# A change to a kernel

A Trainium2 kernel in Tile for eight cores. Each change is traced through the code before it is run; then its result is given, and at the end why.

## The inputs

From the reference program:

~~~python
kernel_name = 'mk_prb_d1_jaxref_r8_18aa20'
~~~

The reference program's inputs, by name, type and shape, before any split over the cores:

~~~text
L0_attn_x: bfloat16 [2, 1024, 256]
L0_attn_wq_down: bfloat16 [256, 192]
L0_attn_wq_nope: bfloat16 [192, 2048]
L0_attn_wq_rope: bfloat16 [192, 1024]
L0_attn_wkv_down: bfloat16 [256, 64]
L0_attn_wv_up: bfloat16 [64, 3072]
L0_attn_wk_nope: bfloat16 [64, 2048]
L0_attn_wk_rope: bfloat16 [64, 1024]
L0_attn_wo: bfloat16 [3072, 256]
L0_ffn_gate_w: bfloat16 [32, 256]
L0_ffn_w_gate_proj: bfloat16 [32, 96, 256]
L0_ffn_w_up_proj: bfloat16 [32, 96, 256]
L0_ffn_w_down_proj: bfloat16 [32, 256, 96]
~~~

## The kernel

This version passes the check below.

~~~python
import numpy as np
import ml_dtypes
import concourse.bass as bass
import concourse.tile as tile
from concourse import mybir
from concourse.kernels.custom_comms.mesh import tile_mesh_allgather_device, tile_mesh_alltoall_device
BF = mybir.dt.bfloat16
F32 = mybir.dt.float32
ACT = mybir.ActivationFunctionType
ALU = mybir.AluOpType
AX = mybir.AxisListType
ET = mybir.EngineType
G4 = ("core_b", "hbm")
CORES = [list(range(8))]
def input_shard_spec():
    return {
        "L0_attn_x": ("core_a", None, None),
        "L0_attn_wq_nope": (None, G4),
        "L0_attn_wq_rope": (None, G4),
        "L0_attn_wv_up": (None, G4),
        "L0_attn_wk_nope": (None, G4),
        "L0_attn_wk_rope": (None, G4),
        "L0_attn_wo": (G4, None),
        "L0_ffn_w_gate_proj": (G4, None, None),
        "L0_ffn_w_up_proj": (G4, None, None),
        "L0_ffn_w_down_proj": (G4, None, None),
    }
def _tables():
    inv = 1.0 / 10000.0 ** (np.arange(0, 64, 2, dtype=np.float32) / np.float32(64))
    fr = np.outer(np.arange(1024, dtype=np.float32), inv).astype(np.float32)
    c = np.cos(fr).T
    s = np.sin(fr).T
    cos = np.concatenate([c, c, c, c], 0)
    sin = np.concatenate([-s, s, -s, s], 0)
    return cos.astype(ml_dtypes.bfloat16), sin.astype(ml_dtypes.bfloat16)
def _consts():
    k = np.zeros((128, 160), np.float32)
    k[:, 0:128] = np.eye(128)
    for r in range(8):
        for p in range(16):
            k[r * 16 + p, 128 + (r // 4) * 16 + p] = 1.0
    return k.astype(ml_dtypes.bfloat16)
def kernel(tc, ins, outs):
    nc = tc.nc
    out = outs[0]
    x = ins["L0_attn_x"]
    SCALE = 1.0 / 192.0**0.5
    RLO, RHI = 1e-30, 1e25
    cos_np, sin_np = _tables()
    cos_d = nc.inline_tensor(cos_np, name="ropecos")
    sin_d = nc.inline_tensor(sin_np, name="ropesin")
    k_d = nc.inline_tensor(_consts(), name="kconsts")
    with (
        tc.tile_pool(name="cst", bufs=1) as cp,
        tc.tile_pool(name="wrk", bufs=3) as wp,
        tc.tile_pool(name="pss", bufs=2, space=bass.MemoryType.PSUM) as psS,
        tc.tile_pool(name="psa", bufs=2, space=bass.MemoryType.PSUM) as psA,
        tc.tile_pool(name="psb", bufs=2, space=bass.MemoryType.PSUM) as psB,
        nc.allow_non_contiguous_dma(reason="weight layouts"),
    ):
        def big():
            return psS.tile([128, 1024], F32, name="s")
        def pa(dt=F32):
            return psA.tile([128, 512 if dt == F32 else 1024], dt, name="a")
        def pb(dt=F32):
            return psB.tile([128, 512 if dt == F32 else 1024], dt, name="b")
        xs = cp.tile([128, 8, 256], BF, name="xs")
        xv = x[0].rearrange("(j p) c -> p j c", p=128)
        nc.sync.dma_start(out=xs[:, 0:4, :], in_=xv[:, 0:4, :])
        nc.sync.dma_start(out=xs[:, 4:8, :], in_=xv[:, 4:8, :])
        kc = cp.tile([128, 160], BF, name="kc")
        nc.scalar.dma_start(out=kc[:], in_=k_d[:, :])
        ident = kc[:, 0:128]
        sel = kc[:, 128:160]
        wqd = cp.tile([128, 2, 192], BF, name="wqd")
        nc.scalar.dma_start(out=wqd[:], in_=ins["L0_attn_wq_down"].rearrange("(h c) r -> c h r", c=128))
        wkn = cp.tile([64, 512], BF, name="wkn")
        nc.sync.dma_start(out=wkn[:], in_=ins["L0_attn_wk_nope"][:, :])
        wqn = cp.tile([96, 2, 512], BF, name="wqn")
        nc.scalar.dma_start(out=wqn[:], in_=ins["L0_attn_wq_nope"].rearrange("(h r) n -> r h n", r=96))
        gw = cp.tile([32, 256], BF, name="gw")
        nc.scalar.dma_start(out=gw[:], in_=ins["L0_ffn_gate_w"][:, :])
        wg = cp.tile([128, 6, 256], BF, name="wg")
        wu = cp.tile([128, 6, 256], BF, name="wu")
        nc.sync.dma_start(out=wg[:], in_=ins["L0_ffn_w_gate_proj"].rearrange("e i c -> (e i) c").rearrange("(p k) c -> p k c", k=6))
        wqr = cp.tile([96, 2, 256], BF, name="wqr")
        nc.sync.dma_start(out=wqr[:], in_=ins["L0_attn_wq_rope"].rearrange("(h r) n -> r h n", r=96))
        wkvd = cp.tile([128, 2, 2, 64], BF, name="wkvd")
        nc.sync.dma_start(out=wkvd[:, :, 0, :], in_=ins["L0_attn_wkv_down"].rearrange("(h c) r -> c h r", c=128))
        wkr = cp.tile([128, 256], BF, name="wkr")
        for lo in (0, 64):
            nc.gpsimd.dma_start(out=wkr[lo:lo + 64, :], in_=ins["L0_attn_wk_rope"][:, :])
        nc.sync.dma_start(out=wu[:], in_=ins["L0_ffn_w_up_proj"].rearrange("e i c -> (e i) c").rearrange("(p k) c -> p k c", k=6))
        cosT = cp.tile([128, 1024], BF, name="cosT")
        sinT = cp.tile([128, 1024], BF, name="sinT")
        nc.sync.dma_start(out=cosT[:], in_=cos_d[:, :])
        nc.sync.dma_start(out=sinT[:], in_=sin_d[:, :])
        wd = cp.tile([128, 2, 8, 96], BF, name="wd")
        for hh in range(2):
            nc.sync.dma_start(out=wd[:, hh, :, :], in_=ins["L0_ffn_w_down_proj"][:, hh * 128:(hh + 1) * 128, :].rearrange("e c i -> c e i"))
        wvu = cp.tile([64, 768], BF, name="wvu")
        nc.gpsimd.dma_start(out=wvu[:], in_=ins["L0_attn_wv_up"][:, :])
        wo = cp.tile([96, 8, 256], BF, name="wo")
        nc.sync.dma_start(out=wo[:], in_=ins["L0_attn_wo"].rearrange("(n d) c -> d n c", d=96))
        mhalf = cp.tile([128, 8], F32, name="mhalf")
        nc.gpsimd.memset(mhalf[:], -0.5)
        va = cp.tile([128, 8, 65], BF, name="va")
        nc.gpsimd.memset(va[:, :, 64:65], 1.0)
        pid = nc.vector.partition_id()
        loc0 = nc.vector.snap((pid % 4) * 8)
        st = cp.tile([128, 8, 6], F32, name="st")
        mv = cp.tile([128, 8, 2], F32, name="mv")
        rstd = cp.tile([128, 8], F32, name="rstd")
        nbias = cp.tile([128, 8], F32, name="nbias")
        xn = cp.tile([128, 8, 256], BF, name="xn")
        xnT = cp.tile([128, 2, 1024], BF, name="xnT")
        wqdT = cp.tile([96, 2, 256], BF, name="wqdT")
        gwT = cp.tile([128, 2, 32], BF, name="gwT")
        wknT = cp.tile([128, 4, 64], BF, name="wknT")
        chT = cp.tile([128, 4, 256], BF, name="chT")
        bq = cp.tile([128, 2, 2, 2, 64], BF, name="bq")
        wqrP = cp.tile([128, 2, 256], BF, name="wqrP")
        wkrP = cp.tile([128, 4, 2, 32], BF, name="wkrP")
        wgT = cp.tile([128, 2, 6, 2, 128], BF, name="wgT")
        wgTf = wgT[:].rearrange("p a b k e -> p (a b k) e")
        wdT = cp.tile([128, 6, 256], BF, name="wdT")
        wvT = cp.tile([96, 2, 4, 64], BF, name="wvT")
        wvo = cp.tile([128, 2, 256], BF, name="wvo")
        latT = cp.tile([128, 1024], BF, name="latT")
        KT = cp.tile([128, 4, 1024], BF, name="KT")
        QT = cp.tile([128, 4, 1024], BF, name="QT")
        hT = cp.tile([128, 6, 1024], BF, name="hT")
        wexp = cp.tile([128, 1024], BF, name="wexp")
        vcopy = lambda o, i: nc.vector.tensor_copy(out=o, in_=i)
        acopy = lambda o, i: nc.scalar.copy(o, i)
        with tc.manual_schedule(engines={ET.PE, ET.Activation, ET.Pool, ET.DVE}):
            def bn(j):
                nc.vector.bn_stats(out=st[:, j, :], in_=xs[:, j, :])
            def ag(j):
                nc.vector.bn_aggr(out=mv[:, j, :], in_=st[:, j, :])
            def rs_(hf):
                sl = slice(4 * hf, 4 * hf + 4)
                nc.vector.tensor_scalar(rstd[:, sl], mv[:, sl, 1], 1e-5, None, ALU.add)
                nc.gpsimd.tensor_tensor(out=rstd[:, sl], in0=rstd[:, sl], in1=mhalf[:, sl], op=ALU.pow)
            def xn_(hf):
                for j in range(4 * hf, 4 * hf + 4):
                    nc.vector.tensor_scalar(xn[:, j, :], xs[:, j, :], mv[:, j, 0:1], rstd[:, j:j + 1], ALU.subtract, ALU.mult)
            def xtrans(hf, ev):
                pt = pa(BF)
                for ch in range(2):
                    for jj in range(4):
                        nc.tensor.transpose(pt[:, ch * 512 + jj * 128: ch * 512 + (jj + 1) * 128], xn[:, 4 * hf + jj, ch * 128:(ch + 1) * 128], ident)
                ev(xnT[:, :, hf * 512:(hf + 1) * 512], pt[:].rearrange("p (a b) -> p a b", a=2))
            blocks = [(w, ch, k) for w in range(2) for k in range(6) for ch in range(2)]
            def wtrans(n0, ev):
                pt = pb(BF)
                for n in range(8):
                    w, ch, k = blocks[n0 + n]
                    nc.tensor.transpose(pt[:, n * 128:(n + 1) * 128], (wg, wu)[w][:, k, ch * 128:(ch + 1) * 128], ident)
                ev(wgTf[:, n0:n0 + 8, :], pt[:].rearrange("p (a b) -> p a b", a=8))
            def wdtrans(k0, nk, ev):
                pt = pb(BF)
                for k in range(nk):
                    for hh in range(2):
                        nc.tensor.transpose(pt[:, k * 256 + hh * 128:k * 256 + (hh + 1) * 128], wd[:, hh, :, :].rearrange("p e (i k) -> p (e i) k", k=6)[:, :, k0 + k], ident)
                ev(wdT[:, k0:k0 + nk, :], pt[:, 0:nk * 256].rearrange("p (a b) -> p a b", a=nk))
            junk = cp.tile([128, 512], BF, name="junk")
            nc.vector.memset(junk[:], 0.0)
            pj = big()
            for i in range(9):
                nc.tensor.matmul(pj[:, 0:512], junk[:, 0:128], junk[:], start=True, stop=True)
            bn(0)
            for j in range(1, 8):
                bn(j)
                ag(j - 1)
                if j == 4:
                    rs_(0)
            ag(7)
            rs_(1)
            xn_(0)
            xn_(1)
            nc.gpsimd.tensor_copy(out=wkvd[:, :, 1, :], in_=wkvd[:, :, 0, :])
            for j in range(2):
                wv_ = wkr[:].rearrange("p (h f j) -> p h f j", h=4, j=2)[:, :, :, j]
                nc.gpsimd.tensor_copy(out=wkrP[:, :, j, :], in_=wv_)
            ptw = pb(BF)
            for ch in range(2):
                for q in range(2):
                    nc.tensor.transpose(ptw[0:96, (q * 2 + ch) * 128:(q * 2 + ch + 1) * 128], wqd[:, ch, q * 96:(q + 1) * 96], ident)
            acopy(wqdT[:].rearrange("p a b -> p (a b)"), ptw[0:96, 0:512])
            ptn = pa(BF)
            for h in range(4):
                nc.tensor.transpose(ptn[:, h * 64: (h + 1) * 64], wkn[:, h * 128:(h + 1) * 128], ident[0:64, 0:64])
            acopy(wknT[:].rearrange("p a b -> p (a b)"), ptn[:, 0:256])
            for i in range(4):
                nc.tensor.matmul(pj[:, 0:512], junk[:, 0:128], junk[:], start=True, stop=True)
            pc = big()
            for h in range(4):
                for q in range(2):
                    nc.tensor.matmul(pc[:, h * 256:(h + 1) * 256], wqn[:, q, h * 128:(h + 1) * 128], wqdT[:, q, :], start=q == 0, stop=q == 1)
            acopy(chT[:], pc[:].rearrange("p (a b) -> p a b", a=4))
            w0 = []
            wtrans(0, lambda o, i: w0.append((o, i)))
            ptg = psS.tile([128, 2048], BF, name="s")
            for ch in range(2):
                nc.tensor.transpose(ptg[:, ch * 32: ch * 32 + 32], gw[:, ch * 128:(ch + 1) * 128], ident[0:32, 0:32])
            vcopy(gwT[:].rearrange("p a b -> p (a b)"), ptg[:, 0:64])
            xtrans(0, acopy)
            pr = pb()
            for ch in range(2):
                for q in range(2):
                    nc.tensor.matmul(pr[:, ch * 256:(ch + 1) * 256], wqdT[:, q, ch * 128:(ch + 1) * 128], wqr[:, q, :], start=q == 0, stop=q == 1)
            xtrans(1, vcopy)
            for j in range(2):
                acopy(wqrP[:].rearrange("p a (h j f) -> p (a h) j f", h=4, j=2)[:, :, j, :],
                      pr[:].rearrange("p (ah f j) -> p ah f j", ah=8, j=2)[:, :, :, j])
            acopy(*w0[0])
        with tc.manual_schedule(engines={ET.SP}):
            pb_ = pa()
            for h in range(4):
                for ch in range(2):
                    o = ch * 256 + (h // 2) * 128 + (1 - h % 2) * 64
                    nc.tensor.matmul(pb_[:, o:o + 64], chT[:, h, ch * 128:(ch + 1) * 128], wknT[:, h, :], start=True, stop=True)
            def unit(u):
                J, k = 1 - u // 6, u % 6
                js = slice(J * 512, (J + 1) * 512)
                pg = pa()
                pu = pb()
                for ch in range(2):
                    nc.tensor.matmul(pg[:], wgT[:, 0, k, ch, :], xnT[:, ch, js], start=ch == 0, stop=ch == 1)
                for ch in range(2):
                    nc.tensor.matmul(pu[:], wgT[:, 1, k, ch, :], xnT[:, ch, js], start=ch == 0, stop=ch == 1)
                th = wp.tile([128, 512], F32, name="th", bufs=3)
                sg = wp.tile([128, 512], BF, name="sg", bufs=3)
                uw = wp.tile([128, 512], BF, name="uw", bufs=8)
                nc.scalar.activation(th[:], pg[:], ACT.Tanh, scale=0.5)
                nc.vector.scalar_tensor_tensor(out=sg[:], in0=th[:], scalar=1.0, in1=pg[:], op0=ALU.add, op1=ALU.mult)
                nc.vector.tensor_tensor(out=uw[:], in0=pu[:], in1=sg[:], op=ALU.mult)
                (nc.vector if u > 9 or u < 1 or u % 2 else nc.gpsimd).tensor_tensor(out=hT[:, k, js], in0=uw[:], in1=wexp[:, js], op=ALU.mult)
            ropes = {}
            def rope_start(which, pair, t2eng=None):
                pp = big()
                for J in range(2):
                    o = pp[:, J * 512:(J + 1) * 512]
                    if which == "k":
                        nc.tensor.matmul(o, wkrP[J * 64:J * 64 + 64, 2 * pair:2 * pair + 2, :, :].rearrange("p a b c -> p (a b c)"), latT[J * 64:J * 64 + 64, J * 512:(J + 1) * 512], start=True, stop=True)
                    else:
                        for ch in range(2):
                            nc.tensor.matmul(o, wqrP[:, ch, pair * 128:(pair + 1) * 128], xnT[:, ch, J * 512:(J + 1) * 512], start=ch == 0, stop=ch == 1)
                raw = wp.tile([128, 1024], BF, name="raw")
                acopy(raw[:], pp[:])
                sw = wp.tile([128, 1024], BF, name="sw")
                for a in range(4):
                    b = a ^ 1
                    (nc.gpsimd if a > 1 and which == "q" and pair == 0 else nc.sync).dma_start(out=sw[b * 32:(b + 1) * 32, :], in_=raw[a * 32:(a + 1) * 32, :])
                t2 = wp.tile([128, 1024], BF, name="t2")
                ropes[which, pair] = (raw, sw, t2)
            def rope_t2(which, pair, eng):
                raw, sw, t2 = ropes[which, pair]
                eng.tensor_tensor(out=t2[:], in0=sw[:], in1=sinT[:], op=ALU.mult)
            def rope_mul(which, pair, eng=None):
                raw, sw, t2 = ropes[which, pair]
                t1 = wp.tile([128, 1024], BF, name="t1", bufs=4)
                (eng or nc.gpsimd).tensor_tensor(out=t1[:], in0=raw[:], in1=cosT[:], op=ALU.mult)
                ropes[which, pair] = (t1, sw, t2)
            def rope_end(which, pair):
                dst = KT if which == "k" else QT
                t1, sw, t2 = ropes[which, pair]
                for q in range(2):
                    s = slice(q * 64, (q + 1) * 64)
                    nc.vector.tensor_tensor(out=dst[s, 2 * pair + q, :], in0=t1[s, :], in1=t2[s, :], op=ALU.add)
            def qabs(pair):
                pp = big()
                for J in range(2):
                    for ch in range(2):
                        nc.tensor.matmul(pp[:, J * 512:(J + 1) * 512], bq[:, ch, pair, :, :].rearrange("p a b -> p (a b)"), xnT[:, ch, J * 512:(J + 1) * 512], start=ch == 0, stop=ch == 1)
                acopy(QT[64:128, 2 * pair, :], pp[64:128, :])
                (vcopy if pair else acopy)(QT[0:64, 2 * pair + 1, :], pp[0:64, :])
            rope_start("q", 0)
            pk = big()
            pl = pa()
            for J in range(2):
                for ch in range(2):
                    nc.tensor.matmul(pk[:, J * 512:(J + 1) * 512], wkvd[:, ch, :, :].rearrange("p a b -> p (a b)"), xnT[:, ch, J * 512:(J + 1) * 512], start=ch == 0, stop=ch == 1)
            for j in range(8):
                for ch in range(2):
                    nc.tensor.matmul(pl[:, j * 32:(j + 1) * 32], xnT[:, ch, j * 128:(j + 1) * 128], gwT[:, ch, :], start=ch == 0, stop=ch == 1)
            lg = cp.tile([128, 8, 32], F32, name="lg")
            vcopy(lg[:].rearrange("p a b -> p (a b)"), pl[:, 0:256])
            acopy(latT[:], pk[:])
            acopy(bq[:].rearrange("p a b c d -> p (a b c d)"), pb_[:])
            rope_start("k", 0)
            for lo in (0, 64):
                hh = KT[lo:lo + 64, :, :].rearrange("p (a b) t -> p a b t", b=2)[:, :, 1 - lo // 64, :]
                nc.gpsimd.dma_start(out=hh, in_=latT[lo:lo + 64, :].unsqueeze(1).broadcast_to([64, 2, 1024]))
            top = cp.tile([128, 8, 8], F32, name="top")
            for j in range(8):
                nc.vector.max(out=top[:, j, :], in_=lg[:, j, :])
            lgl = cp.tile([128, 8, 8], F32, name="lgl")
            vcopy(lgl[:], lg[:, :, bass.ds(loc0, 8)])
            dt_ = cp.tile([128, 8, 16], F32, name="dt_")
            mx = top[:, :, 0:1].broadcast_to([128, 8, 8])
            nc.vector.tensor_tensor(out=dt_[:, :, 0:8], in0=top[:], in1=mx, op=ALU.subtract)
            nc.vector.tensor_tensor(out=dt_[:, :, 8:16], in0=lgl[:], in1=mx, op=ALU.subtract)
            ex = cp.tile([128, 8, 16], F32, name="ex")
            nc.scalar.activation(ex[:], dt_[:], ACT.Exp)
            rope_mul("q", 0)
            rope_mul("k", 0)
            qabs(0)
            msk = cp.tile([128, 8, 8], F32, name="msk")
            nc.vector.tensor_tensor(out=msk[:], in0=lgl[:], in1=top[:, :, 7:8].broadcast_to([128, 8, 8]), op=ALU.is_ge)
            sm = cp.tile([128, 8], F32, name="sm")
            nc.vector.tensor_reduce(out=sm[:], in_=ex[:, :, 0:8], axis=AX.X, op=ALU.add)
            nc.vector.tensor_tensor(out=msk[:], in0=msk[:], in1=ex[:, :, 8:16], op=ALU.mult)
            nc.vector.reciprocal(out=sm[:], in_=sm[:])
            nc.vector.scalar_tensor_tensor(out=msk[:], in0=msk[:], scalar=0.5, in1=sm[:].unsqueeze(2).broadcast_to([128, 8, 8]), op0=ALU.mult, op1=ALU.mult)
            wrep = cp.tile([128, 64, 16], BF, name="wrep")
            vcopy(wrep[:], msk[:].rearrange("p a b -> p (a b)").unsqueeze(2).broadcast_to([128, 64, 16]))
            wtrans(8, acopy)
            wtrans(16, acopy)
            rope_t2("q", 0, nc.vector)
            rope_end("q", 0)
            rope_t2("k", 0, nc.vector)
            rope_end("k", 0)
            pv = pa(BF)
            for i in range(8):
                nc.tensor.transpose(pv[:, i * 64:(i + 1) * 64], latT[0:64, i * 128:(i + 1) * 128], ident[0:64, 0:64])
            acopy(va[:, :, 0:64], pv[:, 0:512].rearrange("p (a b) -> p a b", a=8))
            pt = pa(BF)
            for j in range(8):
                nc.tensor.transpose(pt[:, j * 128:(j + 1) * 128], wrep[:, j * 8:(j + 1) * 8, :].rearrange("p a b -> p (a b)"), ident)
            vcopy(wexp[:], pt[:])
            groups = {
                "B": [[(0, 0), (1, 256), (2, 512), (3, 768)]],
                "J": [[(0, 0), (1, 512)], [(2, 0), (3, 512)], [(4, 0), (5, 512), (7, 896)], [(6, 0)]],
            }
            T0 = {"A": 0, "B": 256, "J": 512}
            TN = {"A": 2, "B": 2, "J": 4}
            loc = {}
            pcs = {}
            ctxn = {}
            cT = {}
            po = {}
            part = {}
            rsall = cp.tile([128, 32], F32, name="rsall")
            rscol = {"J": 0, "B": 16, "A": 24}
            def mask(P, off):
                nc.gpsimd.affine_select(out=P[:, off:off + 128], in_=P[:, off:off + 128], pattern=[[1, 128]], compare_op=ALU.is_ge, fill=0.0, base=0, channel_multiplier=-1)
            def smm(ps, blk, h, i, off):
                t0 = max(T0[blk], 128 * i)
                w = T0[blk] + 128 * TN[blk] - t0
                nc.tensor.matmul(ps[:, off:off + w], KT[:, h, i * 128:(i + 1) * 128], QT[:, h, t0:t0 + w], start=True, stop=True)
                return t0, off + w
            def scores(blk, h, g):
                ps = big()
                P = wp.tile([128, 1024], BF, name="P", bufs=12)
                tot = 0
                for i, off in groups[blk][g]:
                    t0, e = smm(ps, blk, h, i, off)
                    loc[blk, h, i] = (P, off, t0)
                    tot = max(tot, e)
                nc.scalar.activation(P[:, 0:tot], ps[:, 0:tot], ACT.Exp, scale=SCALE)
                for i, off in groups[blk][g]:
                    if 128 * i >= T0[blk]:
                        mask(P, off)
            def scoresA(pair):
                ps = big()
                P = wp.tile([128, 1024], BF, name="P", bufs=12)
                for q in range(2):
                    for i, off in ((0, q * 512), (1, q * 512 + 256)):
                        t0, e = smm(ps, "A", 2 * pair + q, i, off)
                        loc["A", 2 * pair + q, i] = (P, off, t0)
                nc.scalar.activation(P[:].rearrange("p (q s) -> p q s", q=2)[:, :, 0:384], ps[:].rearrange("p (q s) -> p q s", q=2)[:, :, 0:384], ACT.Exp, scale=SCALE)
                for q in range(2):
                    mask(P, q * 512)
                    mask(P, q * 512 + 256)
            def pvmm(blk, h, jjs):
                if (blk, h) not in pcs:
                    pcs[blk, h] = pa()
                pc = pcs[blk, h]
                for jj in jjs:
                    j = T0[blk] // 128 + jj
                    for i in range(j + 1):
                        P, off, t0 = loc[blk, h, i]
                        o = off + 128 * j - t0
                        nc.tensor.matmul(pc[:, jj * 65:jj * 65 + 65], P[:, o:o + 128], va[:, i, :], start=i == 0, stop=i == j)
            def norm(blk, h):
                n = TN[blk]
                if blk not in ctxn:
                    ctxn[blk] = cp.tile([128, n, 256], BF, name="ctxn" + blk)
                    cT[blk] = cp.tile([128, 2, n * 128], BF, name="cT" + blk)
                pcv = pcs[blk, h][:, 0:n * 65].rearrange("p (a b) -> p a b", a=n)
                c0 = rscol[blk] + h * n
                rs = rsall[:, c0:c0 + n]
                nc.vector.reciprocal(out=rs, in_=pcv[:, :, 64])
                nc.vector.tensor_tensor(out=ctxn[blk][:, :, h * 64:(h + 1) * 64], in0=pcv[:, :, 0:64], in1=rs.unsqueeze(2).broadcast_to([128, n, 64]), op=ALU.mult)
            def ctxT(blk, pair):
                n = TN[blk]
                pt = pa(BF)
                for jj in range(n):
                    nc.tensor.transpose(pt[:, jj * 128:(jj + 1) * 128], ctxn[blk][:, jj, pair * 128:(pair + 1) * 128], ident)
                vcopy(cT[blk][:, pair, :], pt[:, 0:n * 128])
            def tailA():
                pc = big()
                pcv = pc[:].rearrange("p (h j b) -> p h j b", h=4, j=2)
                rs = rsall[:, 24:32].rearrange("p (h j) -> p h j", h=4)
                ctxn["A"] = cp.tile([128, 2, 256], BF, name="ctxnA")
                cT["A"] = cp.tile([128, 2, 256], BF, name="cTA")
                cv = ctxn["A"][:].rearrange("p j (h c) -> p h j c", h=4)
                for hp in range(2):
                    for h in (2 * hp, 2 * hp + 1):
                        for j in range(2):
                            for i in range(j + 1):
                                P, off, t0 = loc["A", h, i]
                                o = off + 128 * j - t0
                                nc.tensor.matmul(pcv[:, h, j, 0:65], P[:, o:o + 128], va[:, i, :], start=i == 0, stop=i == j)
                    sl = slice(2 * hp, 2 * hp + 2)
                    nc.vector.reciprocal(out=rs[:, sl, :], in_=pcv[:, sl, :, 64])
                    nc.vector.tensor_tensor(out=cv[:, sl, :, :], in0=pcv[:, sl, :, 0:64], in1=rs[:, sl, :].unsqueeze(3).broadcast_to([128, 2, 2, 64]), op=ALU.mult)
                pt = pa(BF)
                for hp in range(2):
                    for jj in range(2):
                        nc.tensor.transpose(pt[:, hp * 256 + jj * 128:hp * 256 + (jj + 1) * 128], ctxn["A"][:, jj, hp * 128:(hp + 1) * 128], ident)
                    vcopy(cT["A"][:, hp, :], pt[:, hp * 256:(hp + 1) * 256])
            def down(blk, jj):
                po[blk, jj] = pb()
                t = T0[blk] // 128 + jj
                for k in range(6):
                    nc.tensor.matmul(po[blk, jj][:, 0:256], hT[:, k, t * 128:(t + 1) * 128], wdT[:, k, :], start=k == 0, stop=False)
            def proj(blk, jj):
                for pair in range(2):
                    nc.tensor.matmul(po[blk, jj][:, 0:256], cT[blk][:, pair, jj * 128:(jj + 1) * 128], wvo[:, pair, :], start=False, stop=pair == 1)
            XB = {"J0": ("J", 0, 2), "J1": ("J", 2, 2), "B": ("B", 0, 2), "A0": ("A", 0, 1), "A1": ("A", 1, 1)}
            XE = {"B": 4}
            def check_sums():
                okr = cp.tile([128, 32], F32, name="okr")
                okn = cp.tile([128, 1], F32, name="okn")
                part["B"] = cp.tile([128, 516], BF, name="partB")
                nc.vector.tensor_scalar(okr[:], rsall[:], RLO, None, ALU.is_ge)
                nc.vector.scalar_tensor_tensor(out=okr[:], in0=rsall[:], scalar=RHI, in1=okr[:], op0=ALU.is_le, op1=ALU.mult)
                nc.vector.tensor_reduce(out=okn[:], in_=okr[:], axis=AX.X, op=ALU.add)
                nc.vector.tensor_scalar(part["B"][:, 512:516], okn[:].broadcast_to([128, 4]), -1.0, 32.0, ALU.mult, ALU.add)
            def evac(x, q):
                blk, j0, n = XB[x]
                if x not in part:
                    part[x] = cp.tile([128, n * 256 + XE.get(x, 0)], BF, name="part" + x)
                nc.vector.scalar_tensor_tensor(out=part[x][:, q * 256:(q + 1) * 256], in0=xs[:, T0[blk] // 128 + j0 + q, :], scalar=0.25, in1=po[blk, j0 + q][:, 0:256], op0=ALU.mult, op1=ALU.add)
            def finish(x, qs=None):
                blk, j0, n = XB[x]
                for q in qs or range(n):
                    down(blk, j0 + q)
                    proj(blk, j0 + q)
                    evac(x, q)
            got = {}
            red = {}
            every = {}
            def send(x):
                w = XB[x][2] * 256 + XE.get(x, 0)
                if x not in got:
                    got[x] = cp.tile([128, w], BF, name="got" + x)
                tile_mesh_alltoall_device(tc, got[x][:], part[x][:], "R (S p) f -> S (R p) f", replica_groups=CORES, stream=x)
            def reduce(x):
                blk, j0, n = XB[x]
                t0 = T0[blk] + 128 * j0
                h = n * 128
                w = n * 256 + XE.get(x, 0)
                if x not in red:
                    red[x] = cp.tile([32, w], BF, name="red" + x)
                    every[x] = cp.tile([128, 2, w], BF, name="every" + x)
                for q in range(2):
                    e = w if q else h
                    ps = pa() if blk == "A" else big()
                    nc.tensor.matmul(ps[0:32, 0:e - q * h], sel, got[x][:, q * h:e], start=True, stop=True)
                    (vcopy if q and (blk in "AB" or x == "J1") else acopy)(red[x][:, q * h:e], ps[0:32, 0:e - q * h])
                tile_mesh_allgather_device(tc, every[x][:], red[x][:], "R (b p) f -> S (R p) b f", {"b": 2}, replica_groups=CORES, stream=x + "g")
            def store(x, eng=None):
                blk, j0, n = XB[x]
                t0 = T0[blk] + 128 * j0
                eng = eng or nc.sync
                if n == 1:
                    eng.dma_start(out=out[:, t0:t0 + 128, :].rearrange("b p c -> p b c"), in_=every[x][:, :, 0:256])
                else:
                    for b in range(2):
                        (nc.gpsimd if b and x == "B" else eng).dma_start(out=out[b, t0:t0 + 256, :].rearrange("(j p) c -> p j c", p=128), in_=every[x][:, b, 0:512].rearrange("p (j c) -> p j c", j=2))
            def exact_attention():
                Qf = QT[:].rearrange("p h t -> p (h t)")
                Kf = KT[:].rearrange("p h t -> p (h t)")
                with tc.For_i(0, 4, 1) as h:
                    for j in range(8):
                        blk = "A" if j < 2 else "B" if j < 4 else "J"
                        jj = j - T0[blk] // 128
                        w = 128 * (j + 1)
                        ps = big()
                        for s0 in range(0, w, 512):
                            e = min(w, s0 + 512)
                            nc.tensor.matmul(ps[:, s0:e], Qf[:, bass.ds(h * 1024 + j * 128, 128)], Kf[:, bass.ds(h * 1024 + s0, e - s0)], start=True, stop=True)
                        sc = wp.tile([128, 1024], F32, name="sc", bufs=2)
                        vcopy(sc[:, 0:w], ps[:, 0:w])
                        nc.gpsimd.affine_select(out=sc[:, j * 128:w], in_=sc[:, j * 128:w], pattern=[[-1, 128]], compare_op=ALU.is_ge, fill=-3.4e38, base=0, channel_multiplier=1)
                        mx_ = wp.tile([128, 1], F32, name="mx_")
                        nc.vector.tensor_reduce(out=mx_[:], in_=sc[:, 0:w], axis=AX.X, op=ALU.max)
                        nc.vector.tensor_scalar(sc[:, 0:w], sc[:, 0:w], mx_[:], None, ALU.subtract)
                        P = wp.tile([128, 1024], BF, name="P", bufs=12)
                        nc.scalar.activation(P[:, 0:w], sc[:, 0:w], ACT.Exp, scale=SCALE)
                        pt = pa(BF)
                        for i in range(j + 1):
                            nc.tensor.transpose(pt[:, i * 128:(i + 1) * 128], P[:, i * 128:(i + 1) * 128], ident)
                        PT = wp.tile([128, 1024], BF, name="P", bufs=12)
                        vcopy(PT[:, 0:w], pt[:, 0:w])
                        pc = pa()
                        for i in range(j + 1):
                            nc.tensor.matmul(pc[:, 0:65], PT[:, i * 128:(i + 1) * 128], va[:, i, :], start=i == 0, stop=i == j)
                        ri = wp.tile([128, 1], F32, name="ri")
                        nc.vector.reciprocal(out=ri[:], in_=pc[:, 64:65])
                        nc.vector.tensor_scalar(ctxn[blk][:, jj, bass.ds(h * 64, 64)], pc[:, 0:64], ri[:], None, ALU.mult)
                for blk in ("J", "B", "A"):
                    ctxT(blk, 0)
                    ctxT(blk, 1)
                for x in XB:
                    finish(x)
                    send(x)
                    reduce(x)
                    store(x, nc.gpsimd if XB[x][2] == 2 else nc.sync)
            def wvprep1():
                pt = pb(BF)
                for h in range(4):
                    for q in range(2):
                        nc.tensor.transpose(pt[0:96, (q * 4 + h) * 64:(q * 4 + h + 1) * 64], wvu[:, h * 192 + q * 96:h * 192 + (q + 1) * 96], ident[0:64, 0:64])
                vcopy(wvT[:].rearrange("p q h l -> p (q h l)"), pt[0:96, 0:512])
            def wvprep2():
                pw = pa()
                for h in range(4):
                    for q in range(2):
                        nc.tensor.matmul(pw[(h % 2) * 64:(h % 2) * 64 + 64, (h // 2) * 256:(h // 2 + 1) * 256], wvT[:, q, h, :], wo[:, 2 * h + q, :], start=q == 0, stop=q == 1)
                acopy(wvo[:].rearrange("p a b -> p (a b)"), pw[:])
            wvprep1()
            wdtrans(0, 4, acopy)
            rope_start("q", 1)
            rope_t2("q", 1, nc.gpsimd)
            rope_start("k", 1)
            rope_t2("k", 1, nc.gpsimd)
            fill = {
                (0, 2): [lambda: rope_mul("q", 1)],
                (0, 3): [lambda: rope_mul("k", 1)],
                (1, 0): [lambda: qabs(1), lambda: wdtrans(4, 2, acopy)],
                (2, 1): [wvprep2],
            }
            fu = {(0, 0): 0, (0, 1): 1, (0, 2): 2, (0, 3): 3, (1, 0): 4, (1, 2): 5, (1, 3): 6, (2, 0): 7, (2, 2): 8, (2, 3): 9, (3, 0): 10, (3, 2): 11}
            fill.setdefault((1, 0), []).extend([lambda: rope_end("q", 1)])
            fill.setdefault((1, 1), []).extend([lambda: rope_end("k", 1)])
            for h in range(4):
                for g in range(4):
                    scores("J", h, g)
                    if h > 0 and g == 1:
                        pvmm("J", h - 1, [0, 1])
                    if h > 0 and g == 2:
                        pvmm("J", h - 1, [2, 3])
                        norm("J", h - 1)
                    for f in fill.get((h, g), []):
                        f()
                    if (h, g) in fu:
                        unit(fu[h, g])
                if h == 2:
                    ctxT("J", 0)
            scoresA(0)
            pvmm("J", 3, [0, 1])
            scoresA(1)
            pvmm("J", 3, [2, 3])
            norm("J", 3)
            scores("B", 0, 0)
            scores("B", 1, 0)
            tailA()
            scores("B", 2, 0)
            ctxT("J", 1)
            scores("B", 3, 0)
            for h in range(4):
                pvmm("B", h, [0, 1])
                norm("B", h)
            finish("J0")
            send("J0")
            finish("J1")
            send("J1")
        with tc.manual_schedule(engines={ET.PE, ET.Activation, ET.DVE}):
            reduce("J0")
            store("J0")
            ctxT("B", 0)
            ctxT("B", 1)
            check_sums()
            finish("B", [0])
            reduce("J1")
            store("J1")
            finish("B", [1])
            send("B")
            finish("A0")
            send("A0")
            finish("A1")
            send("A1")
            reduce("B")
            reduce("A0")
            reduce("A1")
            store("B")
            store("A0")
            store("A1", nc.scalar)
        ones = cp.tile([128, 1], BF, name="ones")
        nc.gpsimd.memset(ones[:], 1.0)
        pf = pb()
        nc.tensor.matmul(pf[0:1, 0:2], ones[:], every["B"][:, :, 512], start=True, stop=True)
        bad = cp.tile([1, 1], mybir.dt.int32, name="bad")
        badf = cp.tile([1, 1], F32, name="badf")
        nc.vector.tensor_reduce(out=badf[:], in_=pf[0:1, 0:2], axis=AX.X, op=ALU.add)
        vcopy(bad[:], badf[:])
        nbad = nc.values_load(bad[:], skip_runtime_bounds_check_because="only compared with zero, never used as an address")
        with tc.If(nbad > 0):
            exact_attention()
~~~

## The check

Each version is built for the chip and then run in the instruction-level simulator with its race detector on. The run must end, and the outputs must be finite and agree with the reference within bounds. A version can fail by a data race, a semaphore race, a deadlock, NaN or inf, wrong values, a read of memory that it has not written, or a refusal by the build. The simulator fills memory that was never written with NaN and refuses most reads of bytes that still belong to an earlier tile. Tile gives a tile its slot at its first write; tiles of one tag take their slots in the order in which the code first writes them, while other ready work may be reordered; a deadlock over slots is found when the kernel is built.

## Change 1, to the kernel above

~~~diff
--- before.py
+++ after.py
@@ -586,8 +586,10 @@
             ctxT("B", 0)
             ctxT("B", 1)
             check_sums()
-            finish("B", [0])
+            down("B", 0)
+            proj("B", 0)
             reduce("J1")
+            evac("B", 0)
             store("J1")
             finish("B", [1])
             send("B")
~~~

### Trace

1. There is one hunk, in the last `tc.manual_schedule`, with engines PE, Activation and DVE. `finish("B", [0])` becomes `down("B", 0)`, `proj("B", 0)`, and `evac("B", 0)` now follows `reduce("J1")`. It touches PSUM tag "b" (`po["B", 0]`), tag "s" (the reduce), `part["B"]`, `xs`, `red["J1"]`, `every["J1"]`.

2. Is the set of operations the same? In `finish`, `for q in qs or range(n)` with `[0]` gives one trip: `down(blk, j0 + q)`, `proj(blk, j0 + q)`, `evac(x, q)`. `XB["B"]` is `("B", 0, 2)`, so j0 = 0 and the arguments are ("B", 0), ("B", 0) and ("B", 0). Nothing is dropped or duplicated; only the place of one DVE instruction moves.

3. Does `part["B"]` exist at the moved line with the right width? `check_sums()` stays ahead and makes `part["B"] = cp.tile([128, 516], ...)`. `evac` tests `if x not in part`, finds it, and writes columns 0:256. `finish("B", [1])` writes 256:512, and `check_sums` wrote 512:516. All 516 columns are written before `send("B")`, which still stands after both evacs.

4. PSUM slots of tag "b", two slots of one bank each. The first writes, in order, are J0 (2 tiles), J1 (`po["J",2]`, `po["J",3]`), `po["B",0]`, `po["B",1]`, `po["A",0]`, `po["A",1]`. `po["B",0]` takes the slot of `po["J",2]`, and `po["B",1]` that of `po["J",3]`; both were read by the evacs in `finish("J1")`, earlier in the code. `po["A",0]` needs the slot of `po["B",0]`, which is released by the moved evac. That evac precedes `finish("A0")` in the code. Does `reduce("J1")`, now run while `po["B",0]` is live, take a "b" slot? Its line is `ps = pa() if blk == "A" else big()`; blk is "J", so it takes tag "s" and leaves tag "b" alone.

5. Could fixed engine order form a cycle? PE: 6 `down` matmuls, 2 `proj` matmuls, two J1 `sel` matmuls, then `finish("B", [1])`. ACT: acopy for q = 0. DVE: vcopy for q = 1 (since `x == "J1"`), then evac B0, then evac B1. The J1 matmuls wait for `got["J1"]` and for "s" slots, last held by the J0 reduce tiles, whose copies are earlier in the same streams. The DVE vcopy waits only on the second J1 matmul. Evac B0 waits on `proj`, which PE has already passed. Every edge points backward in program order, so no ring closes.

6. Across cores: could `got["J1"]` depend on a peer's evac B0? `send("J1")` stands in the previous scheduled block, after `finish("J1")`, so its data need only `part["J1"]`. The J1 allgather needs each core's `red["J1"]`, written by the two copies ahead of the moved evac. `send("B")` comes later on every core in the same order. The bodies of the mesh helpers are not printed, but their calls keep the same mutual order: allgather J1, alltoall B, alltoall A0 and A1. Only one evac has shifted past one call.

7. Does the partial sum survive the delay? `down` opens with `start=k == 0` and `stop=False`; `proj` closes with `stop=pair == 1`. The J1 matmuls write other banks: tag "s" is two tiles of 4 KiB per partition (4 banks), tags "a" and "b" two banks each, totalling 8. The Trainium skill says `first_mm` clears bits only within the 2 KiB bank holding its output, so the `sel` matmuls with `start=True` leave `po["B",0]` intact.

8. Bank conflict: can evac B0 read its bank while PE writes there? PE's next matmuls are `po["B",1]`, in the other slot; the first reuse, `po["A",0]`, waits on the tile's release. Tile tracks that read after the write.

9. Legality of the moved op: `in0=xs[...]` is in SBUF and `in1=po[...]` is the only PSUM tensor input; the output is bf16 in SBUF. The skill's limit of one PSUM tensor input for VectorE is kept. `store("J1")` reads `every["J1"]` only, so its position after evac is immaterial.

10. Weighing: the riskiest new access is the late read of `po["B", 0]`, held across the J1 reduction. It is closed by `big()` serving that reduction and by evac B0 preceding `finish("A0")` on DVE. The cost is that evac B0 may sit behind the J1 exchange. No fault was met; the forecast is a pass.

Verdict before the run: it passes the check (chance of passing: 95 in 100).

### Result

The version passed the check.

## Why change 1 passed

A near version read memory that it had not written, or went out of bounds:

~~~text
concourse.bass_interp.WorkerFailure: Worker process crashed during simulation: 1 (exit code 1), 2 (exit code 1), 3 (exit code 1), 4 (exit code 1), 5 (exit code 1), 6 (exit code 1), 7 (exit code 1), 8 (exit code 1)
Worker 1 raised RuntimeError: Attempt to read data for sbuf tensor partB_1132 (id: 146) accessed memory that's potentially conflicting with
- partB_1126 (line 446, id: 143)
(The other workers' errors are in this exception's `raised`, and on stderr.)
~~~

From that version to this one:

~~~diff
--- before.py
+++ after.py
@@ -586,4 +586,5 @@
             ctxT("B", 0)
             ctxT("B", 1)
+            check_sums()
             down("B", 0)
             proj("B", 0)
@@ -591,5 +592,4 @@
             evac("B", 0)
             store("J1")
-            check_sums()
             finish("B", [1])
             send("B")
~~~

The change delays only the DVE read of `po["B", 0]` until after `reduce("J1")`. The easiest break was in `part["B"]`, which two functions can allocate. `check_sums` always executes `part["B"] = cp.tile([128, 516], BF, name="partB")`, while `evac` allocates only under `if x not in part`. Here `check_sums()` still stands before `evac("B", 0)`, so the test finds the tile: columns 0:256, 256:512 and 512:516 all land in one tile before `send("B")`.

The near version ran `check_sums()` after `evac("B", 0)`. Evac then created its own `partB`, and `check_sums` rebound the name to a second one in the `bufs=1` pool. Columns 0:256 of that second tile were never written. The message names two tiles, `partB_1126` and `partB_1132`, and refuses a read of the latter whose bytes may still be the former's; the reading instruction is not named, likely the exchange in `send("B")`.

The delayed accumulator also holds: J1's reduction draws on `big()`, not tag "b", and `po["A",0]`, the tile that reuses its slot, is first written in `finish("A0")`, after the evac in the code.

On a chip. No chip run of this version is shown, and a pass in the simulator leaves that open.

The trace in hindsight. The forecast was right. Step 3 decided it: it places `check_sums()` ahead, names the `if x not in part` test, and accounts for all 516 columns. It did not spell out that the reverse order would make a second tile; the near run shows that. Step 7's total is right: four banks for "s" and two each for "a" and "b" make 8. Step 6 rested on mesh helpers whose bodies are not printed; the pass settles its doubt about the exchange order in the simulator only.

To carry over. When a call is moved past another that may allocate the same dictionary entry, check which one creates the tile: an unconditional `cp.tile` run after a conditional one rebinds the name and strands the earlier columns.
